# A change to a kernel

A Trainium2 kernel in raw Bass. Each change is traced through the code before it is run; then its result is given, and at the end why.

## The inputs

From the reference program:

~~~python
kernel_name = 'mk_conv_seq_d1_conv_nchw256_r4_8aa79f'
~~~

The reference program's inputs, by name, type and shape:

~~~text
x: float32 [16, 64, 16, 16]
L0_conv_norm1_g: float32 [64]
L0_conv_norm1_b: float32 [64]
L0_conv_in_w: float32 [192, 64]
L0_conv_in_b: float32 [192]
L0_conv_out_w: float32 [64, 64]
L0_conv_out_b: float32 [64]
L0_conv_proj_w: float32 [64, 64]
L0_conv_proj_b: float32 [64]
L0_conv_norm2_g: float32 [64]
L0_conv_norm2_b: float32 [64]
L0_conv_fc1_w: float32 [256, 64]
L0_conv_fc1_b: float32 [256]
L0_conv_fc2_w: float32 [64, 256]
L0_conv_fc2_b: float32 [64]
~~~

## The kernel

This version passes the check below.

~~~python
from contextlib import ExitStack
import numpy as np
import concourse.bass as bass
from concourse import mybir
F32 = mybir.dt.float32
F32R = mybir.dt.float32r
ALU = mybir.AluOpType
ACT = mybir.ActivationFunctionType
AX = mybir.AxisListType
B, C, HH, WW = 16, 64, 16, 16
WIN, SHIFT = 8, 4
HEADS = 8
D = C // HEADS
HIDDEN = 4 * C
EPS = 1e-6
P = 128
TOK = HH * WW
TILES = B // 2
L = WIN * WIN
PAIRS = TOK // L
BLK = TOK // P
GRP = BLK * 2
M2 = HIDDEN // P
STEP = 2 * TOK
STEPS = TILES // 2
ALL = TILES * TOK
MASK_SPLIT = 5
NV = 12
G1, B1, BQ, BV, OUTB, PROJB, G2, B2, FC2B, FC1B = 0, 1, 2, 4, 5, 6, 7, 8, 9, 10
NM = 12
EARLY = P + NM + NV + 3 * C
LATE = HIDDEN + M2 * C + 3 * P
def swin_block_kernel(nc, x_tok_d, x_ch_d, early_d, late_d, out_d):
    ctx = ExitStack()
    with ctx:
        def sb(name, shape, dtype=F32):
            return ctx.enter_context(nc.sbuf_tensor(name, shape, dtype))
        def bank(name):
            return ctx.enter_context(nc.psum_tensor(name, [P, 512], F32))
        def sem(name):
            return ctx.enter_context(nc.semaphore(name))
        x_tok = sb("x_tok", [P, ALL])
        x_ch = sb("x_ch", [P, ALL])
        early = sb("early", [P, EARLY])
        late = sb("late", [P, LATE])
        ident = early[:, 0:P]
        half_mask = early[:, P:P + 2]
        head_mask = early[:, P + 2:P + 2 + HEADS]
        row_mask = early[:, P + 10:P + 12]
        vec = early[:, P + NM:P + NM + NV]
        w_in_t = early[:, P + NM + NV:EARLY]
        w_fc1_t = late[:, 0:HIDDEN]
        w_fc2_t = late[:, HIDDEN:HIDDEN + M2 * C]
        w_v_x = late[0:C, LATE - 3 * P:LATE - 2 * P]
        out_w_x = late[0:C, LATE - 2 * P:LATE - P]
        proj_w_t = late[0:C, LATE - P:LATE]
        w_qk = sb("w_qk", [P, 2, P])
        w_v = sb("w_v", [P, P])
        b_qk = sb("b_qk", [P, 3])
        b_v = sb("b_v", [P, 1])
        w_out = sb("w_out", [P, 2, C])
        b_out = sb("b_out", [P, 1])
        w_fc1 = sb("w_fc1", [P, HIDDEN])
        w_fc1_r = sb("w_fc1_r", [P, 2, HIDDEN], F32R)
        b_fc1 = sb("b_fc1", [P, M2])
        zeros = sb("zeros", [P, P])
        stats1 = sb("stats1", [P, 2, GRP, 6])
        mv1 = sb("mv1", [P, 2, GRP, 2])
        var1 = sb("var1", [P, 2, GRP])
        rstd1 = sb("rstd1", [P, 2, GRP])
        stats2 = sb("stats2", [P, 2, GRP, 6])
        mv2 = sb("mv2", [P, 2, GRP, 2])
        var2 = sb("var2", [P, 2, GRP])
        rstd2 = sb("rstd2", [P, 2, GRP])
        minus_half = sb("minus_half", [P, GRP])
        xhat = sb("xhat", [P, 2, TOK])
        zhat = sb("zhat", [P, 2, TOK])
        xn = sb("xn", [P, 2, TOK])
        q_bd = sb("q_bd", [P, 2, PAIRS, P])
        k_ch = sb("k_ch", [P, 2, TOK])
        k_mask = sb("k_mask", [P, 2, PAIRS, HEADS, L])
        v_z = sb("v_z", [P, 2, PAIRS, P])
        row_max = sb("row_max", [P, 2, HEADS], F32R)
        minus_ident = sb("minus_ident", [P, P], F32R)
        probs = sb("probs", [P, 2, 512])
        probs_t = sb("probs_t", [P, 2, 512])
        row_sum = sb("row_sum", [P, 2, PAIRS, HEADS])
        recip = sb("recip", [P, PAIRS * HEADS])
        recip_x = sb("recip_x", [P, PAIRS * HEADS, 2 * D])
        recip_t = sb("recip_t", [P, 512])
        attn = sb("attn", [P, PAIRS, 2, L])
        y_all = sb("y_all", [P, ALL])
        z_all = sb("z_all", [P, 2, ALL], F32R)
        hidden = sb("hidden", [P, 2, 4, STEP])
        result = sb("result", [P, 2, STEP])
        ps_s = [bank("ps_s0"), bank("ps_s1")]
        ps_pt = bank("ps_pt")
        ps_u = [bank("ps_u0"), bank("ps_u1")]
        ps_m0, ps_m1, ps_m2 = bank("ps_m0"), bank("ps_m1"), bank("ps_m2")
        ps_h = [ps_s[0], ps_s[1], ps_pt, ps_m0]
        ps_f = ps_u
        s_early, s_late = sem("s_early"), sem("s_late")
        s_xtok, s_xch = [sem(f"s_xtok{i}") for i in range(4)], sem("s_xch")
        s_zeros = sem("s_zeros")
        s_ident, s_kmask0, s_centred1, s_centred2 = (
            sem("s_ident"), sem("s_kmask0"), sem("s_centred1"), sem("s_centred2"))
        s_zero, s_wqkv, s_bps, s_bias, s_lps, s_latew = (
            sem("s_zero"), sem("s_wqkv"), sem("s_bps"), sem("s_bias"), sem("s_lps"), sem("s_latew"))
        s_st1, s_mv1, s_var1, s_rstd1, s_xhat, s_x1, s_xn = (
            sem("s_st1"), sem("s_mv1"), sem("s_var1"), sem("s_rstd1"), sem("s_xhat"), sem("s_x1"), sem("s_xn"))
        s_qk, s_qkch, s_kmask, s_v, s_vz = (
            sem("s_qk"), sem("s_qkch"), sem("s_kmask"), sem("s_v"), sem("s_vz"))
        s_scores, s_max, s_shifted, s_exp, s_sum, s_pt, s_ptsb, s_pv = (
            sem("s_scores"), sem("s_max"), sem("s_shifted"), sem("s_exp"), sem("s_sum"), sem("s_pt"),
            sem("s_ptsb"), sem("s_pv"))
        s_recip, s_recx, s_r, s_rsb, s_attn, s_proj, s_y, s_yt = (
            sem("s_recip"), sem("s_recx"), sem("s_r"), sem("s_rsb"), sem("s_attn"), sem("s_proj"),
            sem("s_y"), sem("s_yt"))
        s_st2, s_mv2, s_var2, s_rstd2, s_zhat, s_zt, s_z, s_zlow = (
            sem("s_st2"), sem("s_mv2"), sem("s_var2"), sem("s_rstd2"), sem("s_zhat"), sem("s_zt"), sem("s_z"),
            sem("s_zlow"))
        s_fc1, s_gelu, s_fc2, s_res = sem("s_fc1"), sem("s_gelu"), sem("s_fc2"), sem("s_res")
        s_out = [sem(f"s_out{s}") for s in range(STEPS)]
        XTOK = [(0, 1), (1, 2), (2, 4), (4, 8)]
        def xtok_load(k):
            return next(i for i, (a, b) in enumerate(XTOK) if a <= k < b)
        def tile_ok(k):
            return 0 <= k < TILES
        block = ctx.enter_context(nc.Block())
        @block.sync
        def _(sp):
            for i, (a, b) in enumerate(XTOK):
                if i == 2:
                    sp.dma_start(late[:], late_d).then_inc(s_late, 16)
                sp.dma_start(x_tok[:, a * TOK:b * TOK], x_tok_d[:, a * TOK:b * TOK]).then_inc(s_xtok[i], 16)
            sp.dma_start(x_ch[:], x_ch_d).then_inc(s_xch, 16)
            for s in range(STEPS):
                sp.wait_ge(s_res, s + 1)
                sp.dma_start(out_d[:, s * STEP:(s + 1) * STEP], result[:, s % 2, :]).then_inc(s_out[s], 16)
            for s in range(STEPS):
                sp.wait_ge(s_out[s], 16)
        @block.tensor
        def _(pe):
            def scores(k, b, p):
                if k == 0 and p % 2 == 0:
                    pe.wait_ge(s_kmask, p // 2 + 1)
                    pe.wait_ge(s_kmask0, p // 2 + 1)
                if k >= 1 and p == 0:
                    pe.wait_ge(s_kmask, k + 2)
                if p == 0:
                    pe.wait_ge(s_qkch, 3 * k + 3)
                if k * PAIRS + p >= 2:
                    pe.wait_ge(s_exp, k * PAIRS + p - 1)
                nc.tensor.matmul(ps_s[p % 2][:], q_bd[:, b, p, :],
                                 k_mask[:, b, p].rearrange("q h j -> q (h j)"),
                                 start=True, stop=True).then_inc(s_scores, 1)
            def shift_scores(k, b, p):
                if k * PAIRS + p == 0:
                    pe.wait_ge(s_ident, 1)
                pe.wait_ge(s_max, k * PAIRS + p + 1)
                nc.tensor.matmul(ps_s[p % 2][:], minus_ident[:],
                                 row_max[:, p % 2, :].unsqueeze(2).to_broadcast([P, HEADS, L]),
                                 start=False, stop=True, skip_group_check=True).then_inc(s_shifted, 1)
            def transpose_probs(k, b, p):
                pe.wait_ge(s_exp, k * PAIRS + p + 1)
                if k * PAIRS + p >= 1:
                    pe.wait_ge(s_ptsb, k * PAIRS + p)
                for hp in range(4):
                    ins = nc.tensor.transpose(ps_pt[:, hp * P:(hp + 1) * P],
                                              probs[:, p % 2, hp * P:(hp + 1) * P], ident)
                ins.then_inc(s_pt, 1)
            def weigh_values(k, b, p):
                pe.wait_ge(s_ptsb, k * PAIRS + p + 1)
                if p == 0:
                    pe.wait_ge(s_vz, 4 * k + 4)
                    if k >= 2:
                        pe.wait_ge(s_attn, k - 1)
                for hp in range(4):
                    ins = nc.tensor.matmul(ps_u[b][32 * hp:32 * hp + 32, p * P:(p + 1) * P],
                                           v_z[:, b, p, 32 * hp:32 * hp + 32],
                                           probs_t[:, p % 2, hp * P:(hp + 1) * P],
                                           start=True, stop=True, tile_position=(0, 32 * hp))
                ins.then_inc(s_pv, 1)
            def x_transpose(k, b):
                pe.wait_ge(s_xhat, k + 1)
                if k >= 1:
                    pe.wait_ge(s_vz, 4 * k)
                for n in range(BLK):
                    ins = nc.tensor.transpose(ps_m0[:, n * P:(n + 1) * P],
                                              xhat[:, b, n * P:(n + 1) * P], ident)
                ins.then_inc(s_x1, 1)
            def project_qk(k, b):
                pe.wait_ge(s_xn, k + 1)
                for i in range(2):
                    ins = nc.tensor.matmul(ps_m0[:, i * TOK:(i + 1) * TOK], w_qk[:, i, :], xn[:, b, :],
                                           start=True, stop=True)
                ins.then_inc(s_qk, 1)
            def project_v(k, b):
                pe.wait_ge(s_qkch, 3 * k + 3)
                for n in range(BLK):
                    ins = nc.tensor.matmul(ps_m0[:, n * P:(n + 1) * P], xn[:, b, n * P:(n + 1) * P], w_v[:],
                                           start=True, stop=True)
                ins.then_inc(s_v, 1)
            def recip_transpose(k, b):
                pe.wait_ge(s_recx, k + 1)
                if k >= 2:
                    pe.wait_ge(s_zlow, 2 * k - 2)
                for p in range(PAIRS):
                    ins = nc.tensor.transpose(
                        ps_m1[:, p * P:(p + 1) * P],
                        recip_x[:, p * HEADS:(p + 1) * HEADS, :].rearrange("q h e -> q (h e)"), ident)
                ins.then_inc(s_r, 1)
            def project_out(k, b):
                pe.wait_ge(s_attn, k + 1)
                if k == 0:
                    pe.wait_ge(s_latew, 3)
                if k >= 1:
                    pe.wait_ge(s_centred2, k)
                for w in range(2):
                    ins = nc.tensor.matmul(ps_m2[C * w:C * w + C, 0:TOK], w_out[:, w, :], attn[:, :, w, :],
                                           start=True, stop=True)
                ins.then_inc(s_proj, 1)
            def y_transpose(k, b):
                pe.wait_ge(s_y, k + 1)
                for n in range(BLK):
                    ins = nc.tensor.transpose(ps_m2[:, n * P:(n + 1) * P],
                                              y_all[:, k * TOK + n * P:k * TOK + (n + 1) * P], ident)
                ins.then_inc(s_yt, 1)
            def z_transpose(k, b):
                pe.wait_ge(s_zhat, k + 1)
                pe.wait_ge(s_rsb, k + 1 + tile_ok(k + 1))
                for n in range(BLK):
                    ins = nc.tensor.transpose(ps_m1[:, n * P:(n + 1) * P],
                                              zhat[:, b, n * P:(n + 1) * P], ident)
                ins.then_inc(s_zt, 1)
            def fc1(s):
                pe.wait_ge(s_zlow, 4 * s + 4)
                if s == 0:
                    pe.wait_ge(s_latew, 8)
                for n in range(4):
                    w, m = n // M2, n % M2
                    if s >= 1:
                        pe.wait_ge(s_gelu, 4 * (s - 1) + n + 1)
                    for part in range(2):
                        ins = nc.tensor.matmul(ps_h[n][:], w_fc1_r[:, part, m * P:(m + 1) * P],
                                               z_all[:, w, s * STEP:(s + 1) * STEP],
                                               start=(part == 0), stop=(part == 1))
                    ins.then_inc(s_fc1, 1)
            def fc2(s):
                if s >= 2:
                    pe.wait_ge(s_res, s - 1)
                for m in range(M2):
                    for w in range(2):
                        n = w * M2 + m
                        pe.wait_ge(s_gelu, 4 * s + n + 1)
                        ins = nc.tensor.matmul(ps_f[s % 2][C * w:C * w + C, :], w_fc2_t[:, m * C:(m + 1) * C],
                                               hidden[:, s % 2, n, :], start=(m == 0), stop=(m == M2 - 1))
                ins.then_inc(s_fc2, 1)
            def tile(t, b):
                last = t == TILES - 1
                for p in range(PAIRS):
                    nk, nb, np_ = (t, b, p + 1) if p + 1 < PAIRS else (t + 1, 1 - b, 0)
                    more = not (last and p == PAIRS - 1)
                    if more:
                        scores(nk, nb, np_)
                    transpose_probs(t, b, p)
                    if p >= 1:
                        weigh_values(t, b, p - 1)
                    elif tile_ok(t - 1):
                        weigh_values(t - 1, 1 - b, PAIRS - 1)
                    if p == 0:
                        if tile_ok(t + 1):
                            project_qk(t + 1, 1 - b)
                        if tile_ok(t - 2):
                            y_transpose(t - 2, b)
                    if p == 1 and tile_ok(t - 1):
                        recip_transpose(t - 1, 1 - b)
                    if p == 2 and tile_ok(t + 1):
                        project_v(t + 1, 1 - b)
                    if p == 3:
                        if tile_ok(t - 1):
                            project_out(t - 1, 1 - b)
                        if tile_ok(t + 2):
                            x_transpose(t + 2, b)
                        if tile_ok(t - 2):
                            z_transpose(t - 2, b)
                    if more:
                        shift_scores(nk, nb, np_)
            def warm_up(columns):
                for _ in range(columns // P):
                    nc.tensor.matmul(ps_pt[:, 0:P], zeros[:], zeros[:], start=True, stop=True)
            pe.wait_ge(s_zeros, 1)
            warm_up(6 * P)
            pe.wait_ge(s_early, 16)
            for i in range(2):
                for w in range(2):
                    ins = nc.tensor.matmul(ps_u[1][C * w:C * w + C, i:i + 1], w_in_t[0:C, i * C:(i + 1) * C],
                                           vec[0:C, B1:B1 + 1], start=True, stop=True)
            ins.then_inc(s_bps, 1)
            warm_up(4 * P)
            x_transpose(0, 0)
            warm_up(2 * P)
            pe.wait_ge(s_wqkv, 4)
            project_qk(0, 0)
            pe.wait_ge(s_late, 16)
            pe.wait_ge(s_bias, 2)
            nc.tensor.matmul(ps_u[1][:, 0:C], out_w_x, proj_w_t[:, 0:C], start=True, stop=True)
            nc.tensor.matmul(ps_u[1][:, C:C + 1], proj_w_t, vec[0:C, OUTB:OUTB + 1],
                             start=True, stop=True)
            for m in range(M2):
                nc.tensor.matmul(ps_u[1][:, C + 1 + m:C + 2 + m], w_fc1_t[0:C, m * P:(m + 1) * P],
                                 vec[0:C, B2:B2 + 1], start=True, stop=True)
            nc.tensor.matmul(ps_u[1][:, C + 3:C + 4], w_v_x, vec[0:C, B1:B1 + 1],
                             start=True, stop=True).then_inc(s_lps, 1)
            warm_up(4 * P)
            project_v(0, 0)
            scores(0, 0, 0)
            x_transpose(1, 1)
            shift_scores(0, 0, 0)
            pe.wait_ge(s_latew, 6)
            for w in range(2):
                ins = nc.tensor.matmul(ps_u[1][C * w:C * w + C, C + 4:C + 5], w_out[:, w, :], b_v[:],
                                       start=True, stop=True)
            ins.then_inc(s_lps, 1)
            for t in range(TILES):
                tile(t, t % 2)
            weigh_values(TILES - 1, 1, PAIRS - 1)
            y_transpose(TILES - 2, 0)
            fc1(0)
            recip_transpose(TILES - 1, 1)
            fc1(1)
            project_out(TILES - 1, 1)
            z_transpose(TILES - 2, 0)
            y_transpose(TILES - 1, 1)
            fc2(0)
            fc1(2)
            fc2(1)
            z_transpose(TILES - 1, 1)
            fc1(3)
            fc2(2)
            fc2(3)
        @block.vector
        def _(dve):
            def bn_stats(k, b, groups, src, stats_b, s_st):
                for n in groups:
                    nc.vector.bn_stats(stats_b[:, b, n, :], src[:, n * C:(n + 1) * C]).then_inc(s_st, 1)
            def bn_aggr(k, b, stats_b, mv_b, s_st, s_mv):
                dve.wait_ge(s_st, GRP * k + GRP)
                for n in range(GRP):
                    ins = nc.vector.bn_aggr(mv_b[:, b, n, :], stats_b[:, b, n, :])
                ins.then_inc(s_mv, 1)
            def groups(ap):
                return ap.rearrange("q (n c) -> q n c", n=GRP)
            def centre(k, b, dst, src, mv_b, s_mv, s_done):
                dve.wait_ge(s_mv, k + 1)
                nc.vector.tensor_tensor(groups(dst[:, b, :]), groups(src),
                                        mv_b[:, b, :, 0:1].to_broadcast([P, GRP, C]),
                                        op=ALU.subtract).then_inc(s_done, 1)
            def scale(k, b, dst, rstd_b, s_centred, s_rstd, s_done):
                dve.wait_ge(s_centred, k + 1)
                dve.wait_ge(s_rstd, k + 1)
                nc.vector.tensor_tensor(groups(dst[:, b, :]), groups(dst[:, b, :]),
                                        rstd_b[:, b, :].unsqueeze(2).to_broadcast([P, GRP, C]),
                                        op=ALU.mult).then_inc(s_done, 1)
            def x_of(k):
                return x_tok[:, k * TOK:(k + 1) * TOK]
            def ln1_stats(k, b):
                dve.wait_ge(s_xtok[xtok_load(k)], 16)
                bn_stats(k, b, range(GRP), x_of(k), stats1, s_st1)
            def ln1_aggr(k, b):
                if k >= 2:
                    dve.wait_ge(s_rstd1, k - 1)
                bn_aggr(k, b, stats1, mv1, s_st1, s_mv1)
            def ln1_centre(k, b):
                if k >= 2:
                    dve.wait_ge(s_x1, k - 1)
                centre(k, b, xhat, x_of(k), mv1, s_mv1, s_centred1)
            def ln1_scale(k, b):
                scale(k, b, xhat, rstd1, s_centred1, s_rstd1, s_xhat)
            def ln2_stats(k, b):
                dve.wait_ge(s_yt, k + 1)
                bn_stats(k, b, range(GRP), ps_m2[:, 0:TOK], stats2, s_st2)
                bn_aggr(k, b, stats2, mv2, s_st2, s_mv2)
            def ln2_centre(k, b):
                if k >= 2:
                    dve.wait_ge(s_zt, k - 1)
                centre(k, b, zhat, ps_m2[:, 0:TOK], mv2, s_mv2, s_centred2)
            def ln2_scale(k, b):
                scale(k, b, zhat, rstd2, s_centred2, s_rstd2, s_zhat)
            def z_low(k, b):
                for w in range(2):
                    dve.wait_ge(s_z, 2 * k + w + 1)
                    nc.vector.tensor_tensor(z_all[C:P, w, k * TOK:(k + 1) * TOK], ps_m1[w * C:(w + 1) * C, 0:TOK],
                                            z_all[0:C, w, k * TOK:(k + 1) * TOK],
                                            op=ALU.subtract).then_inc(s_zlow, 1)
            def find_max(k, b, p):
                dve.wait_ge(s_scores, k * PAIRS + p + 1)
                if k * PAIRS + p >= 2:
                    dve.wait_ge(s_shifted, k * PAIRS + p - 1)
                nc.vector.tensor_reduce(row_max[:, p % 2, :], ps_s[p % 2][:].rearrange("q (h j) -> q h j", h=HEADS),
                                        axis=AX.X, op=ALU.max).then_inc(s_max, 1)
            def sum_rows(k, b, p):
                dve.wait_ge(s_exp, k * PAIRS + p + 1)
                nc.vector.tensor_reduce(row_sum[:, b, p, :],
                                        probs[:, p % 2, :].rearrange("q (h j) -> q h j", h=HEADS),
                                        axis=AX.X, op=ALU.add).then_inc(s_sum, 1)
            def reciprocal(k, b):
                dve.wait_ge(s_sum, PAIRS * k + PAIRS)
                if k >= 1:
                    dve.wait_ge(s_recx, k)
                nc.vector.reciprocal(recip[:], row_sum[:, b].rearrange("q p h -> q (p h)")).then_inc(s_recip, 1)
            def normalise_attn(k, b):
                dve.wait_ge(s_pv, PAIRS * k + PAIRS)
                dve.wait_ge(s_rsb, k + 1)
                if k >= 1:
                    dve.wait_ge(s_proj, k)
                nc.vector.tensor_tensor(attn[:].rearrange("q p w i -> q (p w i)"), ps_u[b][:], recip_t[:],
                                        op=ALU.mult).then_inc(s_attn, 1)
            def residual(k, b):
                dve.wait_ge(s_proj, k + 1)
                if k == 0:
                    dve.wait_ge(s_xch, 16)
                    dve.wait_ge(s_latew, 9)
                nc.vector.scalar_tensor_tensor(y_all[:, k * TOK:(k + 1) * TOK], ps_m2[:, 0:TOK], b_out[:, 0:1],
                                               x_ch[:, k * TOK:(k + 1) * TOK],
                                               op0=ALU.add, op1=ALU.add).then_inc(s_y, 1)
            def finish(s):
                dve.wait_ge(s_fc2, s + 1)
                dve.wait_ge(s_y, 2 * s + 2)
                if s >= 2:
                    dve.wait_ge(s_out[s - 2], 16)
                nc.vector.scalar_tensor_tensor(result[:, s % 2, :], ps_f[s % 2][:], vec[:, FC2B:FC2B + 1],
                                               y_all[:, s * STEP:(s + 1) * STEP],
                                               op0=ALU.add, op1=ALU.add).then_inc(s_res, 1)
            def tile(t, b):
                last = t == TILES - 1
                for p in range(PAIRS):
                    if p + 1 < PAIRS:
                        find_max(t, b, p + 1)
                    elif not last:
                        find_max(t + 1, 1 - b, 0)
                    if p == 0:
                        if tile_ok(t - 2):
                            residual(t - 2, b)
                        if tile_ok(t - 3):
                            z_low(t - 3, 1 - b)
                    if p == 2 and tile_ok(t - 1):
                        normalise_attn(t - 1, 1 - b)
                    if p == 3 and tile_ok(t - 2):
                        ln2_scale(t - 2, b)
                    sum_rows(t, b, p)
                    if p == 1:
                        if tile_ok(t - 2):
                            ln2_stats(t - 2, b)
                        if tile_ok(t + 2):
                            ln1_centre(t + 2, b)
                    if p == 2:
                        if tile_ok(t - 2):
                            ln2_centre(t - 2, b)
                        if tile_ok(t + 2):
                            ln1_scale(t + 2, b)
                    if p == 3:
                        reciprocal(t, b)
                        if tile_ok(t + 3):
                            ln1_stats(t + 3, 1 - b)
                            ln1_aggr(t + 3, 1 - b)
            def mask_k_first(half):
                dve.wait_ge(s_qkch, 1)
                for h in range(MASK_SPLIT):
                    ins = nc.vector.tensor_scalar(k_mask[:, 0, 2 * half:2 * half + 2, h, :],
                                                  k_ch[:, 0, half * P:(half + 1) * P].rearrange("q (p j) -> q p j", p=2),
                                                  head_mask[:, h:h + 1], None, op0=ALU.mult)
                ins.then_inc(s_kmask0, 1)
            nc.vector.memset(zeros[:], 0.0).then_inc(s_zeros, 1)
            ln1_stats(0, 0)
            ln1_aggr(0, 0)
            ln1_centre(0, 0)
            dve.wait_ge(s_early, 16)
            for w in range(2):
                nc.vector.tensor_scalar(w_qk[:, :, w * C:(w + 1) * C],
                                        w_in_t[:, 0:2 * C].rearrange("q (s e) -> q s e", s=2),
                                        vec[:, G1:G1 + 1], half_mask[:, w:w + 1],
                                        op0=ALU.mult, op1=ALU.mult).then_inc(s_wqkv, 1)
            ln1_scale(0, 0)
            for w in range(2):
                nc.vector.tensor_scalar(w_v[:].rearrange("q (h w d) -> q h w d", w=2, d=D)[:, :, w, :],
                                        w_in_t[:, 2 * C:3 * C].rearrange("q (h d) -> q h d", d=D),
                                        vec[:, G1:G1 + 1], half_mask[:, w:w + 1],
                                        op0=ALU.mult, op1=ALU.mult).then_inc(s_wqkv, 1)
            dve.wait_ge(s_bps, 1)
            nc.vector.tensor_tensor(b_qk[:, 0:2], ps_u[1][:, 0:2], vec[:, BQ:BQ + 2], op=ALU.add).then_inc(s_bias, 1)
            dve.wait_ge(s_bias, 1)
            nc.vector.tensor_scalar(b_qk[:, 2:3], b_qk[:, 0:1], float(D) ** -0.5, None,
                                    op0=ALU.mult).then_inc(s_bias, 1)
            nc.vector.tensor_scalar(minus_ident[:], ident, -1.0, None, op0=ALU.mult).then_inc(s_ident, 1)
            ln1_stats(1, 1)
            ln1_aggr(1, 1)
            ln1_centre(1, 1)
            mask_k_first(0)
            ln1_scale(1, 1)
            mask_k_first(1)
            find_max(0, 0, 0)
            dve.wait_ge(s_late, 16)
            nc.vector.tensor_scalar(w_fc1[:], w_fc1_t, vec[:, G2:G2 + 1], None, op0=ALU.mult).then_inc(s_latew, 1)
            dve.wait_ge(s_lps, 1)
            for w in range(2):
                nc.vector.tensor_scalar(w_out[:, w, :], ps_u[1][:, 0:C], row_mask[:, w:w + 1], None,
                                        op0=ALU.mult).then_inc(s_latew, 1)
            nc.vector.tensor_tensor(b_fc1[:], ps_u[1][:, C + 1:C + 1 + M2], vec[:, FC1B:FC1B + M2],
                                    op=ALU.add).then_inc(s_latew, 1)
            nc.vector.tensor_tensor(b_out[:], ps_u[1][:, C:C + 1], vec[:, PROJB:PROJB + 1],
                                    op=ALU.add).then_inc(s_latew, 1)
            nc.vector.tensor_tensor(b_v[:], ps_u[1][:, C + 3:C + 4], vec[:, BV:BV + 1],
                                    op=ALU.add).then_inc(s_latew, 1)
            dve.wait_ge(s_latew, 1)
            nc.vector.tensor_copy(w_fc1_r[:, 0, :], w_fc1[:]).then_inc(s_latew, 1)
            dve.wait_ge(s_latew, 7)
            nc.vector.tensor_tensor(w_fc1_r[:, 1, :], w_fc1[:], w_fc1_r[:, 0, :], op=ALU.subtract).then_inc(s_latew, 1)
            dve.wait_ge(s_latew, 5)
            dve.wait_ge(s_lps, 2)
            nc.vector.tensor_tensor(b_out[:], b_out[:], ps_u[1][:, C + 4:C + 5], op=ALU.add).then_inc(s_latew, 1)
            ln1_stats(2, 0)
            ln1_aggr(2, 0)
            for t in range(TILES):
                tile(t, t % 2)
            residual(TILES - 2, 0)
            z_low(TILES - 3, 1)
            ln2_stats(TILES - 2, 0)
            normalise_attn(TILES - 1, 1)
            ln2_centre(TILES - 2, 0)
            ln2_scale(TILES - 2, 0)
            residual(TILES - 1, 1)
            finish(0)
            z_low(TILES - 2, 0)
            ln2_stats(TILES - 1, 1)
            ln2_centre(TILES - 1, 1)
            ln2_scale(TILES - 1, 1)
            finish(1)
            z_low(TILES - 1, 1)
            finish(2)
            finish(3)
        @block.scalar
        def _(act):
            def evacuate_xn(k, b):
                act.wait_ge(s_x1, k + 1)
                if k >= 2:
                    act.wait_ge(s_v, k - 1)
                nc.scalar.activation(xn[:, b, :], ps_m0[:, 0:TOK], ACT.Copy).then_inc(s_xn, 1)
            def evacuate_qk(k, b):
                act.wait_ge(s_qk, k + 1)
                if k >= 2:
                    act.wait_ge(s_kmask, k)
                nc.scalar.activation(k_ch[:, b, :], ps_m0[:, TOK:2 * TOK], ACT.Identity,
                                     bias=b_qk[:, 1:2]).then_inc(s_qkch, 1)
                if k >= 2:
                    act.wait_ge(s_scores, PAIRS * k - PAIRS)
                for w in range(2):
                    r = slice(C * w, C * w + C)
                    nc.scalar.activation(q_bd[r, b, :, w * L:(w + 1) * L],
                                         ps_m0[r, 0:TOK].rearrange("q (p i) -> q p i", p=PAIRS),
                                         ACT.Identity, bias=b_qk[r, 2:3], scale=float(D) ** -0.5).then_inc(s_qkch, 1)
            def evacuate_v(k, b):
                act.wait_ge(s_v, k + 1)
                if k >= 2:
                    act.wait_ge(s_pv, PAIRS * k - PAIRS)
                for r in range(2):
                    for u in range(2):
                        c = slice(2 * D * u, 2 * D * u + 2 * D)
                        nc.scalar.activation(
                            v_z[L * u:L * u + L, b].rearrange("q (n r) (a e) -> q r n a e", r=2, e=4 * D)[:, r, :, :, c],
                            ps_m0[L * r:L * r + L, 0:TOK].rearrange("q (n a e) -> q n a e", n=BLK, e=4 * D)[:, :, :, c],
                            ACT.Copy).then_inc(s_vz, 1)
            def exponentiate(k, b, p):
                act.wait_ge(s_shifted, k * PAIRS + p + 1)
                if k * PAIRS + p >= 2:
                    act.wait_ge(s_pt, k * PAIRS + p - 1)
                    act.wait_ge(s_sum, k * PAIRS + p - 1)
                nc.scalar.activation(probs[:, p % 2, :], ps_s[p % 2][:], ACT.Exp).then_inc(s_exp, 1)
            def evacuate_pt(k, b, p):
                act.wait_ge(s_pt, k * PAIRS + p + 1)
                if k * PAIRS + p >= 2:
                    act.wait_ge(s_pv, k * PAIRS + p - 1)
                nc.scalar.activation(probs_t[:, p % 2, :], ps_pt[:], ACT.Copy).then_inc(s_ptsb, 1)
            def evacuate_r(k, b):
                act.wait_ge(s_r, k + 1)
                if k >= 1:
                    act.wait_ge(s_attn, k)
                nc.scalar.activation(recip_t[:], ps_m1[:], ACT.Copy).then_inc(s_rsb, 1)
            def evacuate_z(k, b):
                act.wait_ge(s_zt, k + 1)
                for w in range(2):
                    nc.scalar.activation(z_all[0:C, w, k * TOK:(k + 1) * TOK], ps_m1[w * C:(w + 1) * C, 0:TOK],
                                         ACT.Copy).then_inc(s_z, 1)
            def gelu(s, ns=range(4)):
                for n in ns:
                    act.wait_ge(s_fc1, 4 * s + n + 1)
                    if s >= 2:
                        act.wait_ge(s_fc2, s - 1)
                    nc.scalar.activation(hidden[:, s % 2, n, :], ps_h[n][:], ACT.Gelu,
                                         bias=b_fc1[:, n % M2:n % M2 + 1]).then_inc(s_gelu, 1)
            def tile(t, b):
                last = t == TILES - 1
                for p in range(PAIRS):
                    evacuate_pt(t, b, p)
                    if p + 1 < PAIRS:
                        exponentiate(t, b, p + 1)
                    elif not last:
                        exponentiate(t + 1, 1 - b, 0)
                    if p == 1 and tile_ok(t - 1):
                        evacuate_r(t - 1, 1 - b)
                    if p == 0 and tile_ok(t + 1):
                        evacuate_qk(t + 1, 1 - b)
                    if p == 2 and tile_ok(t + 1):
                        evacuate_v(t + 1, 1 - b)
                    if p == 3:
                        if tile_ok(t + 2):
                            evacuate_xn(t + 2, b)
                        if tile_ok(t - 2):
                            evacuate_z(t - 2, b)
            act.dma_start(early[:], early_d).then_inc(s_early, 16)
            evacuate_xn(0, 0)
            act.wait_ge(s_bias, 2)
            act.wait_ge(s_zero, 3)
            evacuate_qk(0, 0)
            evacuate_v(0, 0)
            exponentiate(0, 0, 0)
            evacuate_xn(1, 1)
            for t in range(TILES):
                tile(t, t % 2)
            act.wait_ge(s_latew, 4)
            gelu(0, range(2))
            evacuate_r(TILES - 1, 1)
            gelu(0, range(2, 4))
            gelu(1)
            evacuate_z(TILES - 2, 0)
            gelu(2)
            evacuate_z(TILES - 1, 1)
            gelu(3)
        @block.gpsimd
        def _(pool):
            def rstd(k, b, mv_b, var_b, rstd_b, s_mv, s_var, s_rstd):
                pool.wait_ge(s_mv, k + 1)
                nc.gpsimd.tensor_scalar(var_b[:, b, :], mv_b[:, b, :, 1], 1.0, EPS,
                                        op0=ALU.mult, op1=ALU.add).then_inc(s_var, 1)
                pool.wait_ge(s_var, k + 1)
                nc.gpsimd.tensor_tensor(rstd_b[:, b, :], var_b[:, b, :], minus_half[:],
                                        op=ALU.pow).then_inc(s_rstd, 1)
            def rstd_1(k, b):
                rstd(k, b, mv1, var1, rstd1, s_mv1, s_var1, s_rstd1)
            def rstd_2(k, b):
                rstd(k, b, mv2, var2, rstd2, s_mv2, s_var2, s_rstd2)
            def mask_k(k, b, pairs, heads):
                pool.wait_ge(s_qkch, 3 * k + 1)
                if k >= 2:
                    pool.wait_ge(s_scores, PAIRS * k - PAIRS)
                n = len(pairs)
                for h in heads:
                    ins = nc.gpsimd.tensor_scalar(
                        k_mask[:, b, pairs[0]:pairs[0] + n, h, :],
                        k_ch[:, b, pairs[0] * L:(pairs[0] + n) * L].rearrange("q (p j) -> q p j", p=n),
                        head_mask[:, h:h + 1], 0.0, op0=ALU.mult, op1=ALU.add)
                ins.then_inc(s_kmask, 1)
            def expand_recip(k, b):
                pool.wait_ge(s_recip, k + 1)
                if k >= 1:
                    pool.wait_ge(s_r, k)
                nc.gpsimd.tensor_scalar(recip_x[:], recip[:].unsqueeze(2).to_broadcast([P, PAIRS * HEADS, 2 * D]),
                                        1.0, 0.0, op0=ALU.mult, op1=ALU.add).then_inc(s_recx, 1)
            def tile(t, b):
                if tile_ok(t - 1):
                    expand_recip(t - 1, 1 - b)
                if tile_ok(t + 2):
                    rstd_1(t + 2, b)
                if tile_ok(t + 1):
                    mask_k(t + 1, 1 - b, range(PAIRS), range(HEADS))
                if tile_ok(t - 2):
                    rstd_2(t - 2, b)
            nc.gpsimd.memset(minus_half[:], -0.5).then_inc(s_zero, 1)
            nc.gpsimd.memset(q_bd[:], 0.0).then_inc(s_zero, 1)
            nc.gpsimd.memset(v_z[:], 0.0).then_inc(s_zero, 1)
            pool.wait_ge(s_zero, 1)
            rstd_1(0, 0)
            rstd_1(1, 1)
            pool.wait_ge(s_early, 16)
            mask_k(0, 0, range(0, 2), range(MASK_SPLIT, HEADS))
            mask_k(0, 0, range(2, 4), range(MASK_SPLIT, HEADS))
            for t in range(TILES):
                tile(t, t % 2)
            expand_recip(TILES - 1, 1)
            rstd_2(TILES - 2, 0)
            rstd_2(TILES - 1, 1)
def kernel(**inputs):
    import concourse.bacc as bacc
    from concourse.bass_utils import run_bass_kernel_spmd
    a = {k.replace("L0_conv_", ""): np.asarray(v) for k, v in inputs.items()}
    f = a["x"].dtype
    xr = np.roll(a["x"], (-SHIFT, -SHIFT), (2, 3)).reshape(2, TILES, C, HH // WIN, WIN, WW // WIN, WIN)
    x_ch = xr.transpose(0, 2, 1, 3, 5, 4, 6).reshape(P, ALL)
    x_tok = xr.transpose(5, 4, 6, 1, 3, 0, 2).reshape(P, ALL)
    q = np.arange(P)
    ident = np.eye(P, dtype=f)
    masks = np.zeros((P, NM), f)
    masks[q, q // C] = 1
    masks[q, 2 + q % C // D] = 1
    masks[q, 10 + q // D % 2] = 1
    def heads_twice(v):
        return v.reshape(-1, HEADS, 1, D).repeat(2, 2).reshape(-1, P)
    def twice(v):
        return np.concatenate([v, v], 0)
    in_b = a["in_b"].reshape(3, C)
    vecs = np.stack([twice(a["norm1_g"]), twice(a["norm1_b"]), twice(in_b[0]), twice(in_b[1]), heads_twice(in_b[2])[0],
                     twice(a["out_b"]), twice(a["proj_b"]), twice(a["norm2_g"]), twice(a["norm2_b"]),
                     twice(a["fc2_b"]), a["fc1_b"][:P], a["fc1_b"][P:]], 1)
    early = np.concatenate([ident, masks, vecs, twice(a["in_w"].T)], 1)
    proj_w_t = np.concatenate([a["proj_w"].T, a["proj_w"].T], 1)
    late = np.concatenate([twice(a["fc1_w"].T),
                           a["fc2_w"].T.reshape(M2, P, C).transpose(1, 0, 2).reshape(P, M2 * C),
                           twice(heads_twice(a["in_w"][2 * C:].T)), twice(heads_twice(a["out_w"])),
                           twice(proj_w_t)], 1)
    nc = bacc.Bacc("TRN2", target_bir_lowering=False, num_devices=1)
    arrays, args = {}, []
    for name, v in (("x_tok_d", x_tok), ("x_ch_d", x_ch), ("early_d", early), ("late_d", late)):
        arrays[name] = np.ascontiguousarray(v)
        args.append(nc.dram_tensor(name, v.shape, mybir.dt.from_np(v.dtype), kind="ExternalInput").ap())
    args.append(nc.dram_tensor("out_d", (P, ALL), F32, kind="ExternalOutput").ap())
    swin_block_kernel(nc, *args)
    r = run_bass_kernel_spmd(nc, [arrays], core_ids=[0])
    out = np.asarray(r.results[0]["out_d"]).reshape(2, C, TILES, HH // WIN, WW // WIN, WIN, WIN)
    out = out.transpose(0, 2, 1, 3, 5, 4, 6).reshape(B, C, HH, WW)
    return np.roll(out, (SHIFT, SHIFT), (2, 3))
~~~

## The check

Each version is built for the chip and then run in the instruction-level simulator with its race detector on. The run must end, and the outputs must be finite and agree with the reference within bounds. A version can fail by a data race, a semaphore race, a deadlock, NaN or inf, wrong values, a read of memory that it has not written, or a refusal by the build. The simulator fills memory that was never written with NaN and refuses most reads of bytes that still belong to an earlier tile.

## Change 1, to the kernel above

~~~diff
--- before.py
+++ after.py
@@ -98,7 +98,6 @@
         ps_u = [bank("ps_u0"), bank("ps_u1")]
         ps_m0, ps_m1, ps_m2 = bank("ps_m0"), bank("ps_m1"), bank("ps_m2")
         ps_h = [ps_s[0], ps_s[1], ps_pt, ps_m0]
-        ps_f = ps_u
         s_early, s_late = sem("s_early"), sem("s_late")
         s_xtok, s_xch = [sem(f"s_xtok{i}") for i in range(4)], sem("s_xch")
         s_zeros = sem("s_zeros")
@@ -124,6 +123,11 @@
         XTOK = [(0, 1), (1, 2), (2, 4), (4, 8)]
         def xtok_load(k):
             return next(i for i, (a, b) in enumerate(XTOK) if a <= k < b)
+        def columns(s):
+            n = 2 if s == STEPS - 1 else 1
+            return [slice(i * STEP // n, (i + 1) * STEP // n) for i in range(n)]
+        def out_bank(s, i):
+            return ps_m2 if i else ps_u[s % 2]
         def tile_ok(k):
             return 0 <= k < TILES
         block = ctx.enter_context(nc.Block())
@@ -135,10 +139,12 @@
                 sp.dma_start(x_tok[:, a * TOK:b * TOK], x_tok_d[:, a * TOK:b * TOK]).then_inc(s_xtok[i], 16)
             sp.dma_start(x_ch[:], x_ch_d).then_inc(s_xch, 16)
             for s in range(STEPS):
-                sp.wait_ge(s_res, s + 1)
-                sp.dma_start(out_d[:, s * STEP:(s + 1) * STEP], result[:, s % 2, :]).then_inc(s_out[s], 16)
+                for i, c in enumerate(columns(s)):
+                    sp.wait_ge(s_res, s + 1 + i)
+                    sp.dma_start(out_d[:, s * STEP + c.start:s * STEP + c.stop],
+                                 result[:, s % 2, c]).then_inc(s_out[s], 16)
             for s in range(STEPS):
-                sp.wait_ge(s_out[s], 16)
+                sp.wait_ge(s_out[s], 16 * len(columns(s)))
         @block.tensor
         def _(pe):
             def scores(k, b, p):
@@ -233,11 +239,11 @@
                     ins = nc.tensor.transpose(ps_m1[:, n * P:(n + 1) * P],
                                               zhat[:, b, n * P:(n + 1) * P], ident)
                 ins.then_inc(s_zt, 1)
-            def fc1(s):
+            def fc1(s, ns=range(4)):
                 pe.wait_ge(s_zlow, 4 * s + 4)
                 if s == 0:
                     pe.wait_ge(s_latew, 8)
-                for n in range(4):
+                for n in ns:
                     w, m = n // M2, n % M2
                     if s >= 1:
                         pe.wait_ge(s_gelu, 4 * (s - 1) + n + 1)
@@ -249,13 +255,14 @@
             def fc2(s):
                 if s >= 2:
                     pe.wait_ge(s_res, s - 1)
-                for m in range(M2):
-                    for w in range(2):
-                        n = w * M2 + m
-                        pe.wait_ge(s_gelu, 4 * s + n + 1)
-                        ins = nc.tensor.matmul(ps_f[s % 2][C * w:C * w + C, :], w_fc2_t[:, m * C:(m + 1) * C],
-                                               hidden[:, s % 2, n, :], start=(m == 0), stop=(m == M2 - 1))
-                ins.then_inc(s_fc2, 1)
+                pe.wait_ge(s_gelu, 4 * s + 4)
+                for i, c in enumerate(columns(s)):
+                    for m in range(M2):
+                        for w in range(2):
+                            ins = nc.tensor.matmul(out_bank(s, i)[C * w:C * w + C, c], w_fc2_t[:, m * C:(m + 1) * C],
+                                                   hidden[:, s % 2, w * M2 + m, c],
+                                                   start=(m == 0), stop=(m == M2 - 1))
+                    ins.then_inc(s_fc2, 1)
             def tile(t, b):
                 last = t == TILES - 1
                 for p in range(PAIRS):
@@ -326,12 +333,13 @@
                 tile(t, t % 2)
             weigh_values(TILES - 1, 1, PAIRS - 1)
             y_transpose(TILES - 2, 0)
+            recip_transpose(TILES - 1, 1)
             fc1(0)
-            recip_transpose(TILES - 1, 1)
-            fc1(1)
             project_out(TILES - 1, 1)
+            fc1(1, range(1))
             z_transpose(TILES - 2, 0)
             y_transpose(TILES - 1, 1)
+            fc1(1, range(1, 4))
             fc2(0)
             fc1(2)
             fc2(1)
@@ -425,13 +433,14 @@
                                                x_ch[:, k * TOK:(k + 1) * TOK],
                                                op0=ALU.add, op1=ALU.add).then_inc(s_y, 1)
             def finish(s):
-                dve.wait_ge(s_fc2, s + 1)
                 dve.wait_ge(s_y, 2 * s + 2)
                 if s >= 2:
                     dve.wait_ge(s_out[s - 2], 16)
-                nc.vector.scalar_tensor_tensor(result[:, s % 2, :], ps_f[s % 2][:], vec[:, FC2B:FC2B + 1],
-                                               y_all[:, s * STEP:(s + 1) * STEP],
-                                               op0=ALU.add, op1=ALU.add).then_inc(s_res, 1)
+                for i, c in enumerate(columns(s)):
+                    dve.wait_ge(s_fc2, s + 1 + i)
+                    nc.vector.scalar_tensor_tensor(result[:, s % 2, c], out_bank(s, i)[:, c], vec[:, FC2B:FC2B + 1],
+                                                   y_all[:, s * STEP + c.start:s * STEP + c.stop],
+                                                   op0=ALU.add, op1=ALU.add).then_inc(s_res, 1)
             def tile(t, b):
                 last = t == TILES - 1
                 for p in range(PAIRS):
@@ -526,17 +535,17 @@
             residual(TILES - 2, 0)
             z_low(TILES - 3, 1)
             ln2_stats(TILES - 2, 0)
+            ln2_centre(TILES - 2, 0)
             normalise_attn(TILES - 1, 1)
-            ln2_centre(TILES - 2, 0)
             ln2_scale(TILES - 2, 0)
             residual(TILES - 1, 1)
-            finish(0)
             z_low(TILES - 2, 0)
             ln2_stats(TILES - 1, 1)
             ln2_centre(TILES - 1, 1)
             ln2_scale(TILES - 1, 1)
+            finish(0)
+            z_low(TILES - 1, 1)
             finish(1)
-            z_low(TILES - 1, 1)
             finish(2)
             finish(3)
         @block.scalar
@@ -546,12 +555,13 @@
                 if k >= 2:
                     act.wait_ge(s_v, k - 1)
                 nc.scalar.activation(xn[:, b, :], ps_m0[:, 0:TOK], ACT.Copy).then_inc(s_xn, 1)
-            def evacuate_qk(k, b):
+            def evacuate_k(k, b):
                 act.wait_ge(s_qk, k + 1)
                 if k >= 2:
                     act.wait_ge(s_kmask, k)
                 nc.scalar.activation(k_ch[:, b, :], ps_m0[:, TOK:2 * TOK], ACT.Identity,
                                      bias=b_qk[:, 1:2]).then_inc(s_qkch, 1)
+            def evacuate_q(k, b):
                 if k >= 2:
                     act.wait_ge(s_scores, PAIRS * k - PAIRS)
                 for w in range(2):
@@ -602,6 +612,8 @@
                 last = t == TILES - 1
                 for p in range(PAIRS):
                     evacuate_pt(t, b, p)
+                    if p == 0 and tile_ok(t + 1):
+                        evacuate_k(t + 1, 1 - b)
                     if p + 1 < PAIRS:
                         exponentiate(t, b, p + 1)
                     elif not last:
@@ -609,7 +621,7 @@
                     if p == 1 and tile_ok(t - 1):
                         evacuate_r(t - 1, 1 - b)
                     if p == 0 and tile_ok(t + 1):
-                        evacuate_qk(t + 1, 1 - b)
+                        evacuate_q(t + 1, 1 - b)
                     if p == 2 and tile_ok(t + 1):
                         evacuate_v(t + 1, 1 - b)
                     if p == 3:
@@ -621,20 +633,21 @@
             evacuate_xn(0, 0)
             act.wait_ge(s_bias, 2)
             act.wait_ge(s_zero, 3)
-            evacuate_qk(0, 0)
+            evacuate_k(0, 0)
+            evacuate_q(0, 0)
             evacuate_v(0, 0)
             exponentiate(0, 0, 0)
             evacuate_xn(1, 1)
             for t in range(TILES):
                 tile(t, t % 2)
             act.wait_ge(s_latew, 4)
+            evacuate_r(TILES - 1, 1)
             gelu(0, range(2))
-            evacuate_r(TILES - 1, 1)
+            evacuate_z(TILES - 2, 0)
             gelu(0, range(2, 4))
             gelu(1)
-            evacuate_z(TILES - 2, 0)
+            evacuate_z(TILES - 1, 1)
             gelu(2)
-            evacuate_z(TILES - 1, 1)
             gelu(3)
         @block.gpsimd
         def _(pool):
~~~

### Trace

1. Hunks in order.
- `ps_f` removed; `columns(s)` gives one slice 0:512 for s<3 and two slices (0:256, 256:512) for s=3; `out_bank(3, 1)` is `ps_m2`, otherwise `ps_u[s % 2]`.
- SP: two stores for s=3 on `s_out[3]`, final wait 32.
- `fc1` takes `ns`; `fc2` waits once on `s_gelu >= 4s+4` and increments `s_fc2` per slice.
- PE tail reordered, `fc1(1)` split around `z_transpose(6)` and `y_transpose(7)`.
- `finish` loops over slices; DVE tail reordered.
- `evacuate_qk` split into `evacuate_k` and `evacuate_q`; `evacuate_k` moves ahead of `exponentiate` at p=0.
- ACT tail reordered: `evacuate_r(7)` first, `evacuate_z(6)` and `evacuate_z(7)` earlier.

2. Counts. `s_fc2` and `s_res` take values 1, 2, 3 for s=0..2, then 4 and 5 for s=3. `finish(3)` waits for 4 and 5; SP waits `s_res` 4 and 5. The two stores cover `out_d` columns 1536:1792 and 1792:2048. `sp.wait_ge(s_out[3], 32)` is the full total of both DMAs, and nothing waits at 16 on `s_out[3]` (`finish` waits only on `s_out[0]`, `s_out[1]`). `gelu` waits `s_fc2 >= s - 1` (1, 2) and `fc2` waits `s_res >= s - 1` (1, 2), unchanged in meaning.

3. Split ACT evacuation. Can `evacuate_k(t+1)` before `exponentiate(t, 1)` block? It waits `s_qk >= t+2`. PE at p=0 issues `scores(t,1)`, `transpose_probs(t,0)`, `weigh_values(t-1,3)`, `project_qk(t+1)`; these need `s_exp` of (t,0) and (t-1,3), `s_ptsb` of (t-1,3), and `s_xn >= t+2`, all from ACT instructions issued earlier. `s_kmask >= t+1` comes from `mask_k(t)` in the previous Pool tile, which needs only `s_qkch >= 3t+1`. `evacuate_q` has no `s_qk` wait of its own, but the ACT queue already passed that wait in `evacuate_k`. `s_qkch` increments still come k, q, q. No cycle.

4. Tail, PE against ACT and DVE. `y_transpose(6)` needs `s_y >= 7` from `residual(6)`, which needs `project_out(6)` from tile 7. `recip_transpose(7)` needs `s_recx >= 8` and `s_zlow >= 12`; `z_low(5)` follows `residual(6)` and needs `s_z` 11, 12 from tile 7, so 12 is reached. Pool's `expand_recip(7)` needs `s_recip >= 8` and `s_r >= 7`, both from tile 7. ACT `evacuate_r(7)` needs `s_r >= 8`, `s_attn >= 7`. `fc1(0)` needs `s_zlow >= 4`. `project_out(7)` needs `s_attn >= 8` and `s_centred2 >= 7`: DVE runs `ln2_stats(6)`, `ln2_centre(6)` (`s_zt >= 5`), then `normalise_attn(7)` (`s_pv >= 32`, `s_rsb >= 8`, `s_proj >= 7`). All reachable.

5. `fc1(1, range(1))` needs `s_gelu >= 1`, given by `gelu(0, range(2))`. `z_transpose(6)` needs `s_zhat >= 7` from `ln2_scale(6)` (Pool `rstd_2(6)` follows `expand_recip(7)`) and `s_rsb >= 8`. ACT `evacuate_z(6)` then proceeds, followed by `gelu(0, 2..3)`. `y_transpose(7)` needs `residual(7)`. `fc1(1, 1..3)` needs `s_gelu` 2, 3, 4: reachable. `fc2(0)` needs 4. `gelu(1)` gives 8. `fc1(2)` needs `s_zlow >= 12`, `s_gelu` 5..8. `fc2(1)` needs 8, with no `s_res` wait. `z_transpose(7)` needs `s_zhat >= 8`: DVE runs `z_low(6)`, `ln2_stats(7)`, `ln2_centre(7)`, `ln2_scale(7)`, none needing later PE work. ACT `evacuate_z(7)` passes, `gelu(2)` needs `s_fc2 >= 1`. `fc1(3)` needs `s_zlow >= 16` from `z_low(7)` after `finish(0)`, reachable. `fc2(2)` needs `s_res >= 1`; `gelu(3)` needs `s_fc2 >= 2`; `fc2(3)` needs `s_res >= 2`, 16 gelus. No deadlock appears.

6. Bank `ps_m1`. `recip_transpose(7)` overwrites z(5): `s_zlow >= 12` covers the DVE reads, which followed ACT's. `z_transpose(6)` is behind `s_rsb >= 8`. Does `z_transpose(7)` overwrite before `evacuate_z(6)` and `z_low(6)` read? It waits `s_zhat >= 8`; `ln2_scale(7)` follows `z_low(6)` on DVE, and the Trainium skill, PSUM page, states the VectorE queue is strict FIFO; `z_low(6)` waited `s_z` 13, 14. Several waited DVE instructions (`s_st2`, `s_mv2`, `s_centred2`) lie between. Within `z_low(6)`, w=0 reads partitions 0:64 while ACT may read 64:128: different quadrants, which the same page allows.

7. Banks `ps_h`. With `fc1(0)` now behind `recip_transpose(7)`, are `ps_s`, `ps_pt`, `ps_m0` free? `weigh_values(7,3)` waited `s_ptsb >= 32`, after exp (7,3) and the last `evacuate_pt`; `transpose_probs(7,3)` waited `s_exp >= 32`. `find_max` reads were covered by `shift_scores`. `ps_m0` was last read by `evacuate_v(7)`, covered by `s_vz >= 32`. `fc1(1)` n=0 overwrites `ps_s[0]` only after `s_gelu >= 1`, the read of that bank.

8. Banks `ps_u`. `fc2(0)` writes `ps_u[0]`, last read by `normalise_attn(6)`; `fc2(1)` writes `ps_u[1]`, last read by `normalise_attn(7)`. PE passed `s_attn >= 8` in `project_out(7)`. `fc2(2)` and `fc2(3)` wait `s_res` 1 and 2, the reads by `finish(0)` and `finish(1)`.

9. New use of `ps_m2`: `fc2(3)` i=1 writes columns 256:512. Last earlier readers are `ln2_stats(7)` and `ln2_centre(7)` on columns 0:256, same bank. PE passed `s_zhat >= 8` in `z_transpose(7)`, and `ln2_scale(7)` waited `s_centred2 >= 8`, so the reads are complete. While PE writes `ps_m2`, DVE reads `ps_u[1]` for i=0, a different bank. Earlier, `project_out(7)` waits `s_centred2 >= 7` and `y_transpose(7)` waits `s_y >= 8`.

10. Accumulation in `fc2(3)`. Order per slice: (m0,w0) start, (m0,w1) start, (m1,w0), (m1,w1). w=0 writes quadrants 0–1, w=1 quadrants 2–3; the Trainium skill, PSUM page, says `first_mm` clears only the quadrants written, so the groups are independent. The two slices sit in different banks. Output [64, 256] matches `hidden[..., c]` [128, 256]. `finish` reads `out_bank[:, c]`, all 128 partitions written under that name, one PSUM input.

11. SBUF reuse. `hidden[:, s%2]` rewritten by `gelu(2)`, `gelu(3)` after `s_fc2` 1, 2. `result[:, 1]` in `finish(3)` waits `s_out[1] >= 16`; the i=0 store reads columns 0:256 while DVE writes 256:512, disjoint. `zhat[:, 1]` in `ln2_centre(7)` waits `s_zt >= 6`. `recip_t` in `evacuate_r(7)` waits `s_attn >= 7`. `evacuate_z(7)` writes `z_all` columns 1792:2048 and `fc1(2)` reads 1024:1536, disjoint. `fc1(3)` waits `s_zlow >= 16`. `mv2[:, 1]` rewritten by `bn_aggr(7)` after `ln2_scale(5)` waited `s_rstd2 >= 6`.

12. Weighing. No cycle, count mismatch or unordered access was found. The riskiest new access is the `fc2(3)` write into `ps_m2`, closed by `pe.wait_ge(s_zhat, k + 1)` in `z_transpose(7)`; next is `z_transpose(7)` over `ps_m1`, resting on DVE order behind the same wait. The version is expected to pass.

Verdict before the run: it passes the check (chance of passing: 85 in 100).

### Result

The version passed the check.

## Why change 1 passed

A near version failed with a data race:

~~~text
PsumBankConflict: PSUM bank conflict (core 0): DVE READ(ps_u1) and the earlier PE WRITE(ps_u1) both use PSUM bank 4, partitions 0-31, and nothing orders them: the earlier instruction is PE instruction #526 and engine DVE is only synchronized with PE instructions through #523.
Prior Instruction I-905 :  PE Matmult out=[dt.float32@ps_u1_set+256:[[512, 64], [1, 256]]] in=[dt.float32@hidden_set+2816:[[4096, 128], [1, 256]], dt.float32@late_set+320:[[768, 128], [1, 64]]] start_tensor_calc=False stop_tensor_calc=True tile_size=(128, 64) tile_position=(0, 0) 
[cut]
~~~

From that version to this one:

~~~diff
--- before.py
+++ after.py
@@ -99,5 +99,4 @@
         ps_m0, ps_m1, ps_m2 = bank("ps_m0"), bank("ps_m1"), bank("ps_m2")
         ps_h = [ps_s[0], ps_s[1], ps_pt, ps_m0]
-        ps_f = ps_u
         s_early, s_late = sem("s_early"), sem("s_late")
         s_xtok, s_xch = [sem(f"s_xtok{i}") for i in range(4)], sem("s_xch")
@@ -128,4 +127,6 @@
             n = 2 if s == STEPS - 1 else 1
             return [slice(i * STEP // n, (i + 1) * STEP // n) for i in range(n)]
+        def out_bank(s, i):
+            return ps_m2 if i else ps_u[s % 2]
         def tile_ok(k):
             return 0 <= k < TILES
@@ -256,8 +257,8 @@
                     pe.wait_ge(s_res, s - 1)
                 pe.wait_ge(s_gelu, 4 * s + 4)
-                for c in columns(s):
+                for i, c in enumerate(columns(s)):
                     for m in range(M2):
                         for w in range(2):
-                            ins = nc.tensor.matmul(ps_f[s % 2][C * w:C * w + C, c], w_fc2_t[:, m * C:(m + 1) * C],
+                            ins = nc.tensor.matmul(out_bank(s, i)[C * w:C * w + C, c], w_fc2_t[:, m * C:(m + 1) * C],
                                                    hidden[:, s % 2, w * M2 + m, c],
                                                    start=(m == 0), stop=(m == M2 - 1))
@@ -438,5 +439,5 @@
                 for i, c in enumerate(columns(s)):
                     dve.wait_ge(s_fc2, s + 1 + i)
-                    nc.vector.scalar_tensor_tensor(result[:, s % 2, c], ps_f[s % 2][:, c], vec[:, FC2B:FC2B + 1],
+                    nc.vector.scalar_tensor_tensor(result[:, s % 2, c], out_bank(s, i)[:, c], vec[:, FC2B:FC2B + 1],
                                                    y_all[:, s * STEP + c.start:s * STEP + c.stop],
                                                    op0=ALU.add, op1=ALU.add).then_inc(s_res, 1)
~~~

The weakest place is the split of the last step. `fc2(3)` increments `s_fc2` after each half, so `finish(3)` starts reading columns 0:256 at `s_fc2 >= 4` while PE is still running the four matmuls of columns 256:512. The rule comes from the Trainium skill, "PSUM — Partial Sum Buffer": two engines on one bank × quadrant collide even at different addresses, so the guard goes by bank.

The line that keeps it right is `return ps_m2 if i else ps_u[s % 2]`: the second half goes to another bank. In the near version both halves used `ps_f[s % 2]`, which is `ps_u1` for s=3. Its message names a PE matmul into `ps_u1_set+256`, 64 partitions by 256 columns, against a DVE read of `ps_u1`, partitions 0-31. The moving operand `hidden_set+2816` is 2048 + 512 + 256: buffer 1, n=1, column 256, the matmul m=1, w=0 of the second half. DVE was synchronized through #523, the last matmul of the first half; #526 is three later. The read is the first half of `finish(3)`: its second half waits `s_fc2 >= 5`, which covers that matmul, and `finish(1)` is complete before `fc2(3)` passes `s_res >= 2`.

`ps_m2` is free by then: `pe.wait_ge(s_zhat, k + 1)` in `z_transpose(7)` follows `ln2_centre(7)`. A chip was not run.

The trace in hindsight. The forecast was right. Step 9 decided it: it closed the earlier readers of `ps_m2` with `s_zhat >= 8` and noted that DVE reads `ps_u[1]` while PE writes a different bank, the very overlap that the near version failed on. Step 12 named the write into `ps_m2` as the riskiest access but cited only the `s_zhat` wait, not `out_bank`. Step 3 was false in one count. `mask_k(0, ...)` is called twice, so `mask_k(j)` brings `s_kmask` to j + 2, and `s_kmask >= t+1` comes from `mask_k(t-1)`, the last reader of that `k_ch` buffer, not from `mask_k(t)`. `mask_k` also waits on `s_scores` for k >= 2, not only on `s_qkch`. These waits are met by earlier work, so the step's conclusion of no cycle holds. No step rested on left-out lines. The run settles, for the simulator only, the doubt of steps 6 and 12: `z_transpose(7)` overwriting `ps_m1` after `z_low(6)`, ordered by DVE queue order behind `s_zhat >= 8`.

To carry over. When a matmul output is split into column slices so that evacuation of one slice overlaps the matmuls of the next, check that the slices lie in different PSUM banks (or quadrants), since disjoint columns do not suffice. Then find the wait that covers the last reader of the borrowed bank.
